# A change to a kernel

A Trainium2 kernel in raw Bass. Each change is traced through the code before it is run; then its result is given, and at the end why.

## The inputs

From the reference program:

~~~python
kernel_name = 'mk_lm_tower_d1_tok_ids1024_r4_27d7bc'
~~~

The reference program's inputs, by name, type and shape:

~~~text
x: int32 [16, 512]
L0_tok_emb_0: float32 [5000, 256]
L0_tok_proj_0: float32 [256, 256]
L0_tok_emb_1: float32 [5000, 64]
L0_tok_proj_1: float32 [256, 64]
L0_tok_emb_2: float32 [15000, 16]
L0_tok_proj_2: float32 [256, 16]
L0_tok_emb_3: float32 [7000, 4]
L0_tok_proj_3: float32 [256, 4]
L0_attn_ln1_w: float32 [256]
L0_attn_ln1_b: float32 [256]
L0_attn_Wqk: float32 [64, 256]
L0_attn_bqk: float32 [64]
L0_attn_Wv: float32 [512, 256]
L0_attn_bv: float32 [512]
L0_attn_Wg: float32 [512, 256]
L0_attn_bg: float32 [512]
L0_attn_Wo: float32 [256, 512]
L0_attn_bo: float32 [256]
L0_attn_ln2_w: float32 [256]
L0_attn_ln2_b: float32 [256]
L0_attn_gamma: float32 [4, 64]
L0_attn_beta: float32 [4, 64]
L0_attn_pos_emb: float32 [65]
L0_ffn_w_router: float32 [256]
L0_ffn_W1: float32 [256, 1024]
L0_ffn_b1: float32 [1024]
L0_ffn_W2: float32 [1024, 256]
L0_ffn_b2: float32 [256]
~~~

## The kernel

This version passes the check below. Parts that the changes do not touch are left out, as marked.

~~~python
from contextlib import ExitStack
import numpy as np
import concourse.bass as bass
from concourse import mybir
ALU = mybir.AluOpType
ACT = mybir.ActivationFunctionType
AX = mybir.AxisListType
F32 = mybir.dt.float32
F32R = mybir.dt.float32r
I32 = mybir.dt.int32
P = 128
BATCHES, SEQ = 16, 512
TILES = SEQ // P
# ... lines 14 to 17 left out
D, DC = 256, 2
QK, GROUP, MAX_REL = 64, 64, 32
H, HC = 512, 4
# ... lines 21 to 30 stand in the diff
    ctx = ExitStack()
    with ctx:
        def sb(name, shape, dt=F32):
            return ctx.enter_context(nc.sbuf_tensor(name, shape, dt))
        def sem(name):
            return ctx.enter_context(nc.semaphore(name))
# ... lines 37 to 44 left out
        w_2 = pair("w_2", [P, FC, D])
# ... lines 46 to 50 left out
        early = sb("early", [P, n - sum(w for _, w in LATE)])
        late = sb("late", [P, sum(w for _, w in LATE)])
        def const(name):
# ... lines 54 to 60 stand in the diff
        rel_row = sb("rel_row", [1, 2 * GROUP])
        pos_row = sb("pos_row", [1, MAX_REL + 1])
        bv_rows, bo_rows, b2_rows = (sb(name, [P, 512], F32R) for name in ("bv_rows", "bo_rows", "b2_rows"))
        ones = sb("ones", [P, P], F32R)
        all_rows = sb("all_rows", [P, 3, D])
        ln2w_all, ln2b_all, router_all = (all_rows[:, i, :] for i in range(3))
# ... lines 67 to 75 left out
        zT = pair("zT", [P, DC, SEQ])
# ... lines 77 to 82 left out
        gate = sb("gate", [P, HC, SEQ])
        qk_act = gate[:, 0:2, :]
        x2 = gate[:, 2:4, :].rearrange("p a (b d) -> p (a b) d", d=D)
        scaled = sb("scaled", [P, 2, SEQ])
        heads = sb("heads", [P, 2, SEQ])
# ... lines 88 to 91 left out
        lq = [sb(name, [P, SEQ], F32R) for name in ("lq_hi_hi", "lq_hi_lo")]
        v_or_gated = pair("v_or_gated", [P, HC, SEQ])
# ... lines 94 to 97 left out
        sel = sb("sel", [P, SLOT_TILES, REC])
        junk = sb("junk", [P, SEQ])
# ... lines 100 to 106 stand in the diff
        ys = pair("ys", [P, DC, TOP])
        act = sb("act", [P, 2, 2 * TOP])
        hid = pair("hid", [P, FC // 2, 2 * TOP])
        final = sb("final", [P, SLOT_TILES, D])
        ps = ctx.enter_context(nc.psum_tensor("ps", [P, 8, 512], F32))
        rel_dram = nc.dram_tensor("rel_scratch", [GROUP, 2 * GROUP], F32, kind="Internal").ap()
        by_rank = nc.dram_tensor("by_rank", [SEQ, REC], F32, kind="Internal").ap()
# ... lines 114 to 118 left out
        for name, per in dict(
# ... lines 120 to 122 left out
            z=4, zT_ps=4, zT_hi=2, zT_lo=2,
            qk_ps=1, qk=3, scaled=4, rope=6, lq_hi=3, lq_lo=1,
            v_ps=4, v=4, v_hi=4, v_lo=4, gate_ps=4, gate=4,
# ... lines 126 to 132 stand in the diff
            PER[name] = per
            sems[name] = sem("s_" + name)
        gathered = [sem(f"s_gathered{t}") for t in range(TILES)]
        s_stored = sem("s_stored")
        s_scattered = sem("s_scattered")
        s_sel = sem("s_sel")
        s_final_put = sem("s_final_put")
        s_token_rows = sem("s_token_rows")
        s_const = sem("s_const")
# ... lines 142 to 147 stand in the diff
        s_cast = sem("s_cast")
        s_pool_set = sem("s_pool_set")
        s_set = sem("s_set")
        s_stage = {k: sem("s_stage_" + k) for k in ("proj", "qk", "v", "g", "o", "w1", "w2")}
        s_raw_used = sem("s_raw_used")
        s_scaled = sem("s_wscaled")
        s_bias = sem("s_bias")
        s_whi = sem("s_whi")
        s_wlo = sem("s_wlo")
        def after(eng, name, b, k=None):
            per = PER[name]
            k = per - 1 if k is None else k
            if isinstance(b, int) and b < 0:
                return
            eng.wait_ge(sems[name], b * per + (k + 1))
# ... lines 163 to 182 left out
        def done(ins, name):
            ins.then_inc(sems[name], 1)
# ... lines 185 to 204 left out
        def tok(t):
            return slice(P * t, P * t + P)
        def half(t):
            return slice(D * (t % 2), D * (t % 2) + D)
# ... lines 209 to 212 left out
        raw_o = sel[:, :, :].rearrange("p k n -> p (k n)")[:, 0:HC * D].rearrange("p (c n) -> p c n", c=HC)
        rec_flat = rec[:, :, :].rearrange("p t n -> p (t n)")
# ... lines 215 to 220 stand in the diff
        N_CONST = 16 * 5
        block = ctx.enter_context(nc.Block())
        @block.sync
        def _(sp):
            sp.dma_start(ids[:, 0:BATCHES * TILES], a["ids"]).then_inc(s_ids, 16)
# ... lines 226 to 231 stand in the diff
                sp.dma_start(dst, a[src]).then_inc(s_const, 16)
            sp.dma_start(raw_v, a["w_v"]).then_inc(s_stage["v"], 16)
            sp.dma_start(raw_g, a["w_g"]).then_inc(s_stage["g"], 16)
            sp.dma_start(all_rows[:, :, :].rearrange("p a n -> p (a n)"), a["rows"].partition_broadcast(P)).then_inc(s_const, 16)
            sp.dma_start(late[:, :], a["late"]).then_inc(s_const, 16)
            sp.dma_start(raw_o, a["w_o"]).then_inc(s_stage["o"], 16)
            for c in range(DC):
                sp.dma_start(raw_1[c], a["w_w1"][:, c:c + 1, :]).then_inc(s_stage["w1"], 16)
            sp.wait_ge(s_rel_row, 3)
            sp.dma_start(rel_dram, rel_row[0:1, :].unsqueeze(1).to_broadcast([1, GROUP, 2 * GROUP])).then_inc(s_rel_dram, 16)
            sp.wait_ge(s_rel_dram, 16)
            for g in range(2):
                rows_back = bass.AP(rel_dram.tensor, GROUP - 1, [[2 * GROUP - 1, GROUP], [1, GROUP]])
                sp.dma_start(rel_bias[GROUP * g:GROUP * g + GROUP, :], rows_back).then_inc(s_rel, 16)
            sp.wait_ge(s_wlo, SPLIT["w1"])
            for i in range(2):
                sp.dma_start(raw_2[i], a["w_w2"][:, bass.ts(i, FC // 2), :]).then_inc(s_stage["w2"], 16)
            def store_base(b):
                after(sp, "base", b)
                sp.dma_start(out[bass.ds(b * SEQ, SEQ), :].rearrange("(t p) d -> p t d", p=P), base).then_inc(s_stored, 16)
            def load_selected(b):
# ... lines 253 to 255 left out
                apart(sp, *waits)
                sp.dma_start(sel[:, :, :], by_rank[0:TOP, :].rearrange("(k p) n -> p k n", p=P)).then_inc(s_sel, 16)
            store_base(0)
            load_selected(0)
            with sp.Fori(1, BATCHES) as b:
                store_base(b)
                load_selected(b)
            sp.wait_ge(s_stored, 16 * BATCHES)
            sp.wait_ge(s_final_put, 16 * SLOT_TILES * BATCHES)
        @block.gpsimd
        def _(pool):
# ... lines 267 to 310 left out
            def scatter(b):
                after(pool, "base", b)
                after(pool, "slot", b)
                after(pool, "weight", b)
                done(pool.tensor_copy(rec[:, :, TOKEN].bitcast(I32), token_rows[:, bass.ds(b * TILES, TILES)]), "token")
                after_apart(pool, ("token", b, 0))
                for t in range(TILES):
                    pool.indirect_dma_start(
                        by_rank, bass.IndirectOffsetOnAxis(ap=slot[:, t:t + 1].bitcast(mybir.dt.uint32), axis=0),
                        rec[:, t, :], None,
                    ).then_inc(s_scattered, 16)
            def put_final(b):
                apart(pool, (s_stored, (b + 1) * 16), (s_sel, (b + 1) * 16), (sems["final"], (b + 1) * SLOT_TILES))
                for k in range(SLOT_TILES):
                    pool.indirect_dma_start(
                        out, bass.IndirectOffsetOnAxis(ap=sel[:, k, TOKEN:TOKEN + 1].bitcast(mybir.dt.uint32), axis=0),
                        final[:, k, :], None,
                    ).then_inc(s_final_put, 16)
# ... lines 329 to 333 left out
            def step(b, first=False, second=False, last=False):
# ... lines 335 to 343 left out
                if not first and not second:
                    put_final(b - 2)
# ... lines 346 to 350 left out
                if last:
# ... lines 352 to 354 left out
            step(0, first=True)
            step(1, second=True)
            with pool.Fori(2, BATCHES - 1) as b:
                step(b)
            step(BATCHES - 1, last=True)
            put_final(BATCHES - 2)
            root(2, BATCHES - 1)
            add_base(BATCHES - 1)
            scatter(BATCHES - 1)
            put_final(BATCHES - 1)
        @block.scalar
        def _(sc):
            def split_hi(k, w, raw):
# ... lines 368 to 378 left out
            def switch_table(function):
                sc.activation(table_probe[:, 1:2], table_probe[:, 0:1], function)
            def take_h(b, p):
# ... lines 382 to 384 left out
                done(sc.activation(h[:, 2 * p:2 * p + 2, :], ps[:, 1, :].rearrange("p (t n) -> p t n", t=2),
                                   ACT.Copy, scale=float(D ** 0.5)), "h")
            def make_z(b, p):
                after(sc, "shift0", b)
                for t in (2 * p, 2 * p + 1):
                    item(sc, "zT_ps", b, t - 2)
                    done(sc.activation(z[:, t % 2, :], h[:, t, :], ACT.Identity, bias=shift[0][:, t:t + 1],
                                       scale=rstd[0][:, t:t + 1]), "z")
            def make_y(b, p):
# ... lines 394 to 396 left out
                for t in (2 * p, 2 * p + 1):
                    done(sc.activation(y[:, t, :], x2[:, t, :], ACT.Identity, bias=shift[2][:, t:t + 1],
                                       scale=rstd[2][:, t:t + 1]), "y")
            def zT_hi(b, p):
                after(sc, "zT_ps", b, 2 * p + 1)
                after(sc, "gate_ps", b - 1)
                done(sc.activation(
                    zT[0][:, :, D * p:D * p + D].rearrange("p c (t x) -> p t c x", x=P),
                    ps[:, p, :].rearrange("p (t c x) -> p t c x", t=2, c=DC), ACT.Copy), "zT_hi")
            def take_qk(b):
                after(sc, "qk_ps", b)
                after(sc, "gated_lo", b - 1)
                done(sc.activation(qk_act[:, 0, :], ps[:, 0, :], ACT.Silu, bias=b_qk), "qk")
                for here, there in ((slice(0, QK), slice(QK, P)), (slice(QK, P), slice(0, QK))):
                    done(sc.activation(qk_act[here, 1, :], ps[there, 0, :], ACT.Silu, bias=b_qk[there, :]), "qk")
            def scale_heads(b, p):
                for j in range(2):
# ... lines 414 to 418 left out
                    done(sc.activation(scaled[:, j, :], qk_act[:, j, :], ACT.Identity,
                                       bias=head_bias[:, 2 * p + j:2 * p + j + 1],
                                       scale=head_gain[:, 2 * p + j:2 * p + j + 1]), "scaled")
            def take_v(b, ts):
                for t in ts:
                    after(sc, "v_ps", b, t)
                    after(sc, "out_ps", b - 1)
                    done(sc.activation(v[:, t, :], ps[:, 2 + t % 2, :], ACT.Silu), "v")
            def take_gate(b, e):
                after(sc, "gate_ps", b, e)
                if e < 2:
                    after(sc, "scaled", b)
                else:
                    after(sc, "base", b - 1)
                done(sc.activation(gate[:, e, :], ps[:, e % 2, :], ACT.Silu, bias=b_g[:, e:e + 1]), "gate")
            def take_ys(b):
                after(sc, "ys_ps", b)
                done(sc.activation(ys[0][:, :, :], ps[:, 7, :].rearrange("p (c n) -> p c n", c=DC), ACT.Copy), "ys_hi")
            def gelu(b, g):
                after(sc, "ff1_ps", b, g)
                item(sc, "hid_lo", b, g - 2)
                for f in (2 * g, 2 * g + 1):
                    done(sc.activation(act[:, g % 2, TOP * (f % 2):TOP * (f % 2) + TOP], ps[:, 5 + 2 * (g % 2), half(f)],
                                       ACT.Gelu_apprx_tanh, bias=b_1[:, f:f + 1]), "act")
            def hid_hi(b, g):
                after(sc, "act", b, 2 * g + 1)
                after(sc, "ff2_ps", b - 1, g)
                done(sc.activation(hid[0][:, g, :], act[:, g % 2, :], ACT.Copy), "hid_hi")
# ... lines 447 to 451 left out
            def v_hi(b, ts):
                for t in ts:
                    after(sc, "v", b, t)
                    after(sc, "wo_ps", b - 1)
                    done(sc.activation(v_split[0][:, t, :], v[:, t, :], ACT.Copy), "v_hi")
# ... lines 457 to 460 left out
            def lq_hi(b):
                after(sc, "rope", b, 2)
                after(sc, "out_ps", b - 1)
                for o in (lq[0][0:QK, :], lq[0][QK:P, :], lq[1][0:QK, :]):
                    done(sc.activation(o, heads[0:QK, 0, :], ACT.Copy), "lq_hi")
# ... lines 466 to 468 left out
                done(sc.activation(kv[0][:, :], ps[:, 3, :], ACT.Copy), "kv_hi")
                done(sc.activation(kv[1][QK:P, :], ps[0:QK, 3, :], ACT.Copy), "kv_hi")
# ... lines 471 to 477 stand in the diff
            rows_hi(0, 1)
            take_h(0, 0)
# ... lines 480 to 483 left out
            switch_table(ACT.Silu)
            make_z(0, 0)
            make_z(0, 1)
            zT_hi(0, 0)
            zT_hi(0, 1)
# ... lines 489 to 492 left out
            def step(b, first=False, second=False, last=False):
                more = not last
# ... lines 495 to 497 left out
                v_hi(b, (0, 1))
# ... lines 499 to 502 left out
                if first:
                    split_hi("o", w_o, raw_o)
                    sc.wait_ge(s_stage["w1"], 16 * DC)
# ... lines 506 to 513 stand in the diff
                take_gate(b, 2)
                take_lk(b)
# ... lines 516 to 522 stand in the diff
                if more:
                    rows_hi(b + 1, 1)
                gated_hi(b, 0)
                if more:
                    rows_hi(b + 1, 2)
                    take_h(b + 1, 0)
                gated_hi(b, 1)
# ... lines 530 to 540 stand in the diff
                        sc.activation(w_2[0][:, bass.ts(i, FC // 2), :], raw_2[i], ACT.Copy).then_inc(s_whi, 1)
# ... lines 542 to 565 stand in the diff
                step(b)
            step(BATCHES - 1, last=True)
# ... lines 568 to 570 left out
            take_ys(BATCHES - 1)
            for g in range(FC // 2):
                gelu(BATCHES - 1, g)
                hid_hi(BATCHES - 1, g)
        @block.vector
        def _(ve):
            ve.memset(ids[:, BATCHES * TILES:], VOCAB).then_inc(s_set, 1)
            ve.wait_ge(s_ids, 16)
            ve.tensor_scalar(ids[:, 0:BATCHES * TILES], ids[:, 0:BATCHES * TILES].bitcast(mybir.dt.uint32),
                             float(VOCAB), None, ALU.min).then_inc(s_cast, 1)
# ... lines 581 to 587 stand in the diff
            def split_half_lo(k, i, w, raw):
                ve.wait_ge(s_whi, SPLIT[k] - 1 + i)
                ve.tensor_tensor(w[1], raw, f32(w[0]), ALU.subtract).then_inc(s_wlo, 1)
            def split_row(rows_, raw, before_):
                ve.tensor_copy(rows_[0:1, :], raw).then_inc(s_bias, 1)
                ve.wait_ge(s_bias, before_ + 1)
                ve.tensor_tensor(rows_[32:33, :], raw, f32(rows_[0:1, :]), ALU.subtract).then_inc(s_bias, 1)
            def scale_weight(k, raw):
                ve.wait_ge(s_raw_used, 1 + ("qk", "g", "v").index(k))
                for c in range(DC):
                    ve.tensor_scalar(raw[:, c, :], raw[:, c, :], ln1_w[:, c:c + 1], None, ALU.mult).then_inc(s_scaled, 1)
# ... lines 599 to 604 left out
            def root_arg(i, b, scale, add):
                after(ve, f"mv{i}", b)
                after(ve, f"rstd{i}", b - 1)
                if i != 1:
                    after(ve, f"shift{i}", b - 1)
                    ve.tensor_scalar(neg_mean[i][:, :], mv[i][:, :, 0], -1.0, None, ALU.mult)
                done(ve.tensor_scalar(arg[i][:, :], mv[i][:, :, 1], scale, add, ALU.mult, ALU.add), f"arg{i}")
            def rows_lo(b, t):
                after(ve, "rows_hi", b, t)
                done(ve.tensor_tensor(rowsT[1][:, t % 2, :], ps[:, 0, 0:EC * P], f32(rowsT[0][:, t % 2, :]),
                                      ALU.subtract), "rows_lo")
# ... lines 616 to 620 left out
            def zT_lo(b, p):
                after(ve, "zT_hi", b, p)
                o = zT[1][:, :, D * p:D * p + D].rearrange("p c (t x) -> p t c x", x=P)
                hi = f32(zT[0][:, :, D * p:D * p + D]).rearrange("p c (t x) -> p t c x", x=P)
                done(ve.tensor_tensor(o, ps[:, p, :].rearrange("p (t c x) -> p t c x", t=2, c=DC), hi,
                                      ALU.subtract), "zT_lo")
            def rope(b, p):
                after(ve, "scaled", b, 2 * p)
                after(ve, "quad_ps", b - 1)
                after(ve, "lkT_ps", b - 1)
                done(ve.tensor_tensor(heads[:, p, :], scaled[:, 0, :], cos, ALU.mult), "rope")
                after(ve, "scaled", b, 2 * p + 1)
# ... lines 633 to 635 left out
            def split_lq(b):
                after(ve, "lq_hi", b)
                done(ve.tensor_tensor(lq[1][QK:P, :], heads[0:QK, 0, :], f32(lq[0][0:QK, :]), ALU.subtract), "lq_lo")
            def take_ys(b):
                after(ve, "ys_hi", b)
                done(ve.tensor_tensor(ys[1][:, :, :], ps[:, 7, :].rearrange("p (c n) -> p c n", c=DC), f32(ys[0][:, :, :]),
                                      ALU.subtract), "ys_lo")
            def split_hidden(b, g):
                after(ve, "hid_hi", b, g)
                done(ve.tensor_tensor(hid[1][:, g, :], act[:, g % 2, :], f32(hid[0][:, g, :]), ALU.subtract), "hid_lo")
            def result(b):
                after(ve, "ff2_ps", b)
                sel_loaded(ve, b)
                final_put(ve, b - 1)
                for k in range(SLOT_TILES):
                    done(ve.scalar_tensor_tensor(final[:, k, :], ps[:, 6, half(k)], sel[:, k, WEIGHT:WEIGHT + 1],
                                                 sel[:, k, D:2 * D], ALU.mult, ALU.add), "final")
            def take_lk(b):
                after(ve, "lk_hi", b)
                done(ve.tensor_tensor(lk[:, :, 1, :], ps[:, 3, 0:TILES * QK].rearrange("p (t c) -> p t c", c=QK),
                                      f32(lk[:, :, 0, :]), ALU.subtract), "lk_lo")
            def take_quad(b):
                after(ve, "quad_ps", b)
                blocks = [slice(GROUP * g, GROUP * g + GROUP) for g in range(2)]
                for g, r in enumerate(blocks):
                    done(ve.scalar_tensor_tensor(
                        pre[r, :, :], ps[r, 2, :].rearrange("p (t x) -> p t x", x=P)[:, :, r], 1.0 / GROUP,
                        rel_bias[r, :].unsqueeze(1).to_broadcast([GROUP, TILES, GROUP]), ALU.mult, ALU.add), "pre")
                after(ve, "out_ps", b - 1)
                for g, r in enumerate(blocks):
                    after(ve, "pre", b, g)
                    done(ve.scalar_tensor_tensor(attnT[r, :, r], pre[r, :, :], 0.0, pre[r, :, :],
                                                 ALU.max, ALU.mult), "attn")
            def split_kv(b):
                after(ve, "kv_hi", b)
                done(ve.tensor_tensor(kv[1][0:QK, :], ps[0:QK, 3, :], f32(kv[0][0:QK, :]), ALU.subtract), "kv_lo")
            def take_out(b, e):
                after(ve, "out_ps", b, e)
                after(ve, "gate", b, e)
                done(ve.tensor_tensor(gate[:, e, :], ps[:, 2 if e % 2 == 0 else 4, :], gate[:, e, :], ALU.mult), "prod")
                after(ve, "gated_hi", b, e)
                done(ve.tensor_tensor(gated[1][:, e, :], gate[:, e, :], f32(gated[0][:, e, :]), ALU.subtract), "gated_lo")
            def wo_stats(b, p):
                after(ve, "wo_ps", b, p)
                normal_stats(1, b, p, lambda t: ps[:, 3 + p, half(t)])
                if p == 1:
                    root_arg(1, b, 1.0, EPS)
            def tail2(b, p, between=None):
                after(ve, "rstd1", b)
                after(ve, "h_plus", b)
                for t in (2 * p, 2 * p + 1):
                    done(ve.scalar_tensor_tensor(x2[:, t, :], ps[:, 3 + p, half(t)], mv[1][:, t, 0:1], ln2w_all,
                                                 ALU.subtract, ALU.mult), "t2")
                for t in (2 * p, 2 * p + 1):
                    after(ve, "t2", b, t)
                    done(ve.scalar_tensor_tensor(x2[:, t, :], x2[:, t, :], rstd[1][:, t:t + 1], h_plus[:, t, :],
                                                 ALU.mult, ALU.add), "h2")
                if between:
                    between()
                after(ve, "h2", b, 2 * p + 1)
                normal_stats(2, b, p, lambda t: x2[:, t, :])
                if p == 1:
                    root_arg(2, b, 1.0, EPS)
            def scores(b, p):
                after(ve, "tanh", b - 1)
# ... lines 701 to 726 stand in the diff
            def make_weight(b):
                after(ve, "tanh", b)
# ... lines 729 to 736 stand in the diff
            h_stats(0, 0)
            scale_weight("qk", raw_qk)
            ve.tensor_tensor(b_qk, b_qk, ps[:, 3, 0:1], ALU.add).then_inc(s_bias, 1)
# ... lines 740 to 754 left out
            zT_lo(0, 0)
            zT_lo(0, 1)
            ve.tensor_tensor(b_g, b_g, ps[:, 4, 0:HC], ALU.add).then_inc(s_bias, 1)
# ... lines 758 to 764 stand in the diff
            ve.wait_ge(s_pool_set, 4)
            ve.wait_ge(s_rel, 16 * 2)
            def step(b, first=False, second=False, last=False):
                more = not last
                rope(b, 0)
                if first:
# ... lines 771 to 778 stand in the diff
                rope(b, 1)
# ... lines 780 to 796 stand in the diff
                take_out(b, 0)
                if more:
                    rows_lo(b + 1, 2)
                take_out(b, 1)
                if more:
# ... lines 802 to 827 stand in the diff
                tail2(b, 1)
            step(0, first=True)
            step(1, second=True)
# ... lines 831 to 842 stand in the diff
            result(BATCHES - 1)
        @block.tensor
        def _(pe):
            def bias_products(k):
                pe.wait_ge(s_stage[k], 16)
                if k == "qk":
                    for c in range(DC):
                        m = pe.matmul(ps[:, 3, 0:1], raw_qk[:, c, :], ln1_b[:, c:c + 1], start=(c == 0), stop=(c == 1))
                if k == "g":
                    for e in range(HC):
                        for c in range(DC):
                            m = pe.matmul(ps[:, 4, e:e + 1], raw_g[:, c, tok(e)], ln1_b[:, c:c + 1],
                                          start=(c == 0), stop=(c == 1))
                if k == "v":
                    for c in range(DC):
                        m = pe.matmul(ps[0:1, 5, :], ln1_b[:, c:c + 1], raw_v[:, c, :], start=(c == 0), stop=(c == 1))
                m.then_inc(s_raw_used, 1)
            def rows_T(b, t):
# ... lines 861 to 865 left out
                for c in range(EC):
                    m = pe.transpose(ps[:, 0, tok(c)], rows[:, t, tok(c)], ident)
                done(m, "rowsT_ps")
            def embed_mm(b, t):
                after(pe, "rows_lo", b, t)
                if t == 0:
                    after(pe, "gate", b - 1)
                if t == 2:
                    after(pe, "h", b, 0)
                for c in range(EC):
                    m = mm3(pe, ps[:, 1, half(t)], both(rowsT, lambda x: x[:, t % 2, tok(c)]),
                            both(w_proj, lambda x: x[:, c, :]), c == 0, c == EC - 1)
                if t % 2:
                    done(m, "h_ps")
            def z_T(b, p):
                after(pe, "rows_lo", b)
                after(pe, "h", b)
                for t in (2 * p, 2 * p + 1):
                    after(pe, "z", b, t)
                    for c in range(DC):
                        m = pe.transpose(ps[:, t // 2, D * (t % 2) + P * c:D * (t % 2) + P * c + P],
                                         z[:, t % 2, tok(c)], ident)
                    done(m, "zT_ps")
# ... lines 889 to 914 left out
            def selected_T(b):
                sel_loaded(pe, b)
                after(pe, "act", b - 1)
                for c in range(DC):
                    for k in range(SLOT_TILES):
                        m = pe.transpose(ps[:, 7, TOP * c + P * k:TOP * c + P * k + P], sel[:, k, tok(c)], ident)
                done(m, "ys_ps")
            def ff1(b, g):
                if g == 0:
                    after(pe, "ys_hi", b)
                    after(pe, "ys_lo", b)
                if g >= 2:
                    after(pe, "act", b, 2 * g - 3)
                for f in (2 * g, 2 * g + 1):
                    for c in range(DC):
                        m = mm3(pe, ps[:, 5 + 2 * (g % 2), half(f)], both(w_1, lambda x: x[:, c, tok(f)]),
                                both(ys, lambda x: x[:, c, :]), c == 0, c == 1)
                done(m, "ff1_ps")
            def ff2(b, gs):
                for g in gs:
                    after(pe, "hid_lo", b, g)
                    if g == 0:
                        after(pe, "final", b - 1)
                        pe.matmul(ps[:, 6, :], ones[:, :], b2_rows[:, :], start=True, stop=False, skip_group_check=True)
                    for f in (2 * g, 2 * g + 1):
                        for k in range(SLOT_TILES):
                            slots = slice(TOP * (f % 2) + P * k, TOP * (f % 2) + P * k + P)
                            for i, j in ((0, 0), (1, 0), (0, 1)):
                                m = pe.matmul(ps[:, 6, half(k)], hid[i][:, g, slots], w_2[j][:, f, :],
                                              start=False, stop=(f == FC - 1 and j == 1),
                                              skip_group_check=True)
                    done(m, "ff2_ps")
            def quad(b):
                after(pe, "rope", b)
                after(pe, "v", b)
                for t in range(TILES):
                    m = pe.matmul(ps[:, 2, tok(t)], heads[QK:P, 1, tok(t)], heads[QK:P, 0, tok(t)],
                                  start=True, stop=True)
                done(m, "quad_ps")
                for t in range(TILES):
                    m = pe.transpose(ps[:, 3, QK * t:QK * t + QK], heads[0:QK, 1, tok(t)], ident[0:QK, 0:QK])
                done(m, "lkT_ps")
# ... lines 957 to 965 left out
            def outs(b, e):
                bank = 2 if e % 2 == 0 else 4
                if e == 1:
                    after(pe, "rank", b - 1)
                if e == 0:
                    after(pe, "kv_lo", b)
                    after(pe, "lq_lo", b)
                    after(pe, "attn", b)
                if e >= 2:
                    after(pe, "prod", b, e - 2)
                for i in range(2):
                    pe.matmul(ps[:, bank, :], kv[i][:, tok(e)], lq[i][:, :], start=(i == 0), stop=False,
                              skip_group_check=True)
                for t in range(TILES):
                    m = pe.matmul(ps[:, bank, tok(t)], v[:, t, tok(e)], attnT[:, t, :],
                                  start=False, stop=True, skip_group_check=True)
                done(m, "out_ps")
            def project(b, p):
                after(pe, "gated_lo", b)
                pe.matmul(ps[:, 3 + p, :], ones[:, :], bo_rows[:, :], start=True, stop=False, skip_group_check=True)
                for t in (2 * p, 2 * p + 1):
                    for e in range(HC):
                        m = mm3(pe, ps[:, 3 + t // 2, half(t)], both(gated, lambda x: x[:, e, tok(t)]),
                                both(w_o, lambda x: x[:, e, :]), False, e == HC - 1, shared=True)
                    if t % 2:
                        done(m, "wo_ps")
            def score_row(b):
                after(pe, "score", b)
                after(pe, "t2", b)
                for t in range(TILES):
                    m = pe.transpose(ps[:, 4, tok(t)], score[:, t:t + 1].to_broadcast([P, P]), ident)
                done(m, "srow_ps")
# ... lines 998 to 1000 left out
            pe.wait_ge(s_wlo, SPLIT["proj"])
            embed_mm(0, 0)
            rows_T(0, 1)
            bias_products("qk")
            embed_mm(0, 1)
            rows_T(0, 2)
            bias_products("g")
            embed_mm(0, 2)
            rows_T(0, 3)
            embed_mm(0, 3)
            bias_products("v")
            z_T(0, 0)
            z_T(0, 1)
            pe.wait_ge(s_wlo, SPLIT["qk"])
            def step(b, first=False, second=False, last=False):
                more = not last
# ... lines 1017 to 1029 stand in the diff
                if not first and not second:
                    ff2(b - 2, (2, 3))
                gates(b, 0)
# ... lines 1033 to 1040 stand in the diff
                kvs(b)
                if more:
                    embed_mm(b + 1, 0)
                    rows_T(b + 1, 1)
                outs(b, 0)
                if more:
                    embed_mm(b + 1, 1)
                    rows_T(b + 1, 2)
                outs(b, 1)
                if more:
# ... lines 1051 to 1060 stand in the diff
                    ff1(b - 1, 1)
                if first:
                    pe.wait_ge(s_wlo, SPLIT["o"])
                    pe.wait_ge(s_bias, 9)
# ... lines 1065 to 1083 stand in the diff
                ff1(BATCHES - 1, g)
            ff2(BATCHES - 1, range(FC // 2))
def constants():
    half = QK // 2
    inv = (np.float32(10000.0) ** (-np.arange(half, dtype=np.float32) / np.float32(half))).astype(np.float32)
    ang = (np.arange(SEQ, dtype=np.float32)[:, None] * inv[None, :]).astype(np.float32)
    sin, cos = np.sin(ang).T, np.cos(ang).T
    return {
        "cos": np.concatenate([cos] * 4).astype(np.float32),
        "sin": np.concatenate([-sin, sin, sin, -sin]).astype(np.float32),
        "ident": np.eye(P, dtype=np.float32),
        "before": (np.arange(P)[None, :] < np.arange(P)[:, None]).astype(np.float32),
    }
def kernel(**inputs):
# ... lines 1098 to 1115 left out
    def by_head(x):
        q, lq, k, lk = x
        cols = []
        for lin, quad in ((lq, q), (lk, k)):
            cols += [np.concatenate([lin, swap(quad)]), np.concatenate([swap(lin), quad])]
        return np.ascontiguousarray(np.stack(cols, 1))
    bqk = g["L0_attn_bqk"]
    columns = {
        "ln1_w": column(g["L0_attn_ln1_w"], DC),
        "ln1_b": column(g["L0_attn_ln1_b"], DC),
        "b_qk": column(np.concatenate([bqk, swap(bqk)]), 1),
        "b_g": column(g["L0_attn_bg"], HC),
        "b_1": column(g["L0_ffn_b1"], FC),
        "head_gain": by_head(g["L0_attn_gamma"]),
        "head_bias": by_head(g["L0_attn_beta"]),
        **constants(),
    }
    def side_by_side(names):
        return np.ascontiguousarray(np.concatenate([columns[name] for name, _ in names], 1))
    arrays = {
        "ids": np.ascontiguousarray(g["x"].reshape(-1, P).T),
        "token_rows": np.ascontiguousarray(np.arange(BATCHES * SEQ, dtype=np.int32).reshape(-1, P).T),
# ... lines 1138 to 1142 left out
        "w_o": rows_of(g["L0_attn_Wo"].T, HC),
        "w_w1": rows_of(g["L0_ffn_W1"], DC),
# ... lines 1145 to 1150 stand in the diff
        "rows": np.concatenate([g["L0_attn_ln2_w"], g["L0_attn_ln2_b"], g["L0_ffn_w_router"].reshape(-1)]),
        "pos": g["L0_attn_pos_emb"][:MAX_REL + 1].reshape(1, -1),
# ... lines 1153 to 1156 left out
    out = nc.dram_tensor("out_0", (BATCHES * SEQ, D), F32, kind="ExternalOutput").ap()
    build(nc, aps, out)
    r = run_bass_kernel_spmd(nc, [{"in_" + k: x for k, x in arrays.items()}], core_ids=[0])
    return r.results[0]["out_0"].reshape(BATCHES, SEQ, D)
~~~

## The check

Each version is built for the chip and then run in the instruction-level simulator with its race detector on. The run must end, and the outputs must be finite and agree with the reference within bounds. A version can fail by a data race, a semaphore race, a deadlock, NaN or inf, wrong values, a read of memory that it has not written, or a refusal by the build. The simulator fills memory that was never written with NaN and refuses most reads of bytes that still belong to an earlier tile. The race detector takes semaphore waits and drains, with what follows from them, as order. Queue order serves between TensorE's matmuls and transposes, except in the row-tile case below; on another engine it does not order a compute instruction's write after an earlier compute instruction's read, whatever the distance. It also counts as data races, when nothing orders them, two engines on one PSUM bank and 32-partition quadrant, reads included; two matmuls from different row tiles of one tiling mode into one bank and quadrant; and two Pool instructions in which different Q7 cores both read or both write the same 16 partitions, the cores being counted from each operand's start partition. A wait on an engine's compute instruction covers its earlier compute instructions. Most reads of SBUF or PSUM bytes last written under another tensor's name are refused, padding included.

## Change 1, to the kernel above

~~~diff
--- before.py
+++ after.py
@@ -21,10 +21,12 @@
 F, FC = 1024, 8
 TOP = 256
 EPS = 1e-5
+TINY = 2.0 ** -126
+SCORE_SCALE = 2.0 ** 24
 SLOT_TILES = TOP // P
 WEIGHT, TOKEN = 2 * D, 2 * D + 1
 REC = 2 * D + 2
-LATE = [("before", P), ("cos", SEQ), ("sin", SEQ)]
+LATE = [("cos", SEQ), ("sin", SEQ)]
 COLUMNS = [("ident", P), ("head_gain", 4), ("head_bias", 4), ("ln1_w", DC), ("ln1_b", DC),
            ("b_qk", 1), ("b_g", HC), ("b_1", FC)] + LATE
 def build(nc, a, out):
@@ -54,7 +56,7 @@
             c = cols[name]
             k = early.shape[1]
             return early[:, c] if c.stop <= k else late[:, c.start - k:c.stop - k]
-        ident, head_gain, head_bias, ln1_w, ln1_b, b_qk, b_g, b_1, before, cos, sin = (
+        ident, head_gain, head_bias, ln1_w, ln1_b, b_qk, b_g, b_1, cos, sin = (
             const(name) for name, _ in COLUMNS)
         rel_bias = sb("rel_bias", [P, GROUP])
         table_probe = sb("table_probe", [1, 2])
@@ -100,7 +102,7 @@
         junk8 = junk[:, :].bitcast(mybir.dt.uint8)
         pre = junk[:, 0:TILES * GROUP].rearrange("p (t x) -> p t x", x=GROUP)
         score = sb("score", [P, TILES])
-        counts = sb("counts", [P, TILES, 3])
+        ties = sb("ties", [P, 2 * SEQ - P], mybir.dt.bfloat16)
         rank = sb("rank", [P, TILES])
         slot = sb("slot", [P, TILES], I32)
         half_tanh = sb("half_tanh", [P, TILES])
@@ -126,7 +128,7 @@
             lkT_ps=1, lk_hi=1, lk_lo=1, quad_ps=1, pre=2, attn=2,
             kv_ps=4, kv_hi=2, kv_lo=1, out_ps=4, prod=4, gated_hi=4, gated_lo=4,
             wo_ps=2, t2=4, h2=4, y=4, score=4, base=4,
-            srow_ps=1, count=11, rank=1, slot=1, tanh=1, weight=1, token=1,
+            srow_ps=1, rank=4, slot=1, tanh=1, weight=1, token=1,
             ys_ps=1, ys_hi=1, ys_lo=1,
             ff1_ps=4, act=8, hid_hi=4, hid_lo=4, ff2_ps=4, final=2, ids=1,
         ).items():
@@ -142,6 +144,7 @@
         s_pos = sem("s_pos")
         s_ids = sem("s_loaded_ids")
         s_early = sem("s_early")
+        s_before = sem("s_before")
         s_rel_row = sem("s_rel_row")
         s_rel_dram = sem("s_rel_dram")
         s_rel = sem("s_rel")
@@ -215,6 +218,7 @@
         rec_half = [rec_flat[:, REC * 2 * i:REC * 2 * i + F] for i in range(2)]
         raw_1 = [x.rearrange("p (c n) -> p c n", c=1) for x in rec_half]
         raw_2 = [x.rearrange("p (c n) -> p c n", c=FC // 2) for x in rec_half]
+        before = scaled[:, 0, 0:P]
         bv_raw = junk[0:1, :]
         bo_raw, b2_raw = (h_plus[0:1, i:i + 2, :].rearrange("p a n -> p (a n)") for i in (0, 2))
         SPLIT = dict(proj=1, qk=2, v=3, g=4, o=5, w1=7, w2=9)
@@ -226,6 +230,7 @@
             sp.dma_start(raw_proj, a["w_proj"]).then_inc(s_stage["proj"], 16)
             sp.dma_start(early[:, :], a["early"]).then_inc(s_early, 16)
             sp.dma_start(token_rows[:, :], a["token_rows"]).then_inc(s_token_rows, 16)
+            sp.dma_start(before, a["before"]).then_inc(s_before, 16)
             sp.dma_start(pos_row[:, :], a["pos"]).then_inc(s_pos, 16)
             sp.dma_start(raw_qk, a["w_qk"]).then_inc(s_stage["qk"], 16)
             for dst, src in ((bv_raw, "b_v"), (bo_raw, "b_o"), (b2_raw, "b_2")):
@@ -471,7 +476,7 @@
             def router_tanh(b):
                 after(sc, "score", b)
                 after(sc, "weight", b - 1)
-                done(sc.activation(half_tanh[:, :], score[:, :], ACT.Tanh, scale=0.5), "tanh")
+                done(sc.activation(half_tanh[:, :], score[:, :], ACT.Tanh, scale=0.5 / SCORE_SCALE), "tanh")
             sc.wait_ge(s_pool_set, 4)
             split_hi("proj", w_proj, raw_proj)
             rows_hi(0, 0)
@@ -506,8 +511,9 @@
                     for c in range(DC):
                         sc.activation(w_1[0][:, c:c + 1, :], raw_1[c], ACT.Copy).then_inc(s_whi, 1)
                 take_v(b, (2, 3))
+                v_hi(b, (2, 3))
+                lq_hi(b)
                 take_gate(b, 0)
-                v_hi(b, (2, 3))
                 take_gate(b, 1)
                 if not first:
                     router_tanh(b - 1)
@@ -516,7 +522,6 @@
                 take_gate(b, 3)
                 if more:
                     rows_hi(b + 1, 0)
-                lq_hi(b)
                 take_kv(b)
                 if not first:
                     switch_table(ACT.Gelu_apprx_tanh)
@@ -530,11 +535,17 @@
                 if more:
                     rows_hi(b + 1, 3)
                 gated_hi(b, 2)
-                if not first:
-                    take_ys(b - 1)
-                if more:
+                if more:
+                    if not first:
+                        take_ys(b - 1)
                     take_h(b + 1, 1)
                 gated_hi(b, 3)
+                if last:
+                    take_ys(b - 1)
+                    for g in range(FC // 2):
+                        gelu(b - 1, g)
+                        hid_hi(b - 1, g)
+                    return
                 if first:
                     sc.wait_ge(s_stage["w2"], 16 * 2)
                     for i in range(2):
@@ -542,24 +553,20 @@
                 if not first:
                     gelu(b - 1, 0)
                     hid_hi(b - 1, 0)
-                if more:
-                    make_z(b + 1, 0)
+                make_z(b + 1, 0)
                 if not first:
                     gelu(b - 1, 1)
                     hid_hi(b - 1, 1)
-                if more:
-                    zT_hi(b + 1, 0)
-                    make_z(b + 1, 1)
+                zT_hi(b + 1, 0)
+                make_z(b + 1, 1)
                 if not first:
                     gelu(b - 1, 2)
                     hid_hi(b - 1, 2)
-                if more:
-                    zT_hi(b + 1, 1)
-                if not first:
                     gelu(b - 1, 3)
+                zT_hi(b + 1, 1)
+                switch_table(ACT.Silu)
+                if not first:
                     hid_hi(b - 1, 3)
-                if more:
-                    switch_table(ACT.Silu)
             step(0, first=True)
             step(1, second=True)
             with sc.Fori(2, BATCHES - 1) as b:
@@ -581,7 +588,8 @@
             for rows_ in (bv_rows, bo_rows, b2_rows):
                 ve.memset(f32(rows_[:, :]), 0.0).then_inc(s_set, 1)
             ve.memset(f32(ones[:, :]), 1.0).then_inc(s_set, 1)
-            ve.memset(counts[:, :, :], 0.0).then_inc(s_set, 1)
+            ve.memset(ties[:, 0:SEQ - P], -TINY).then_inc(s_set, 1)
+            ve.memset(ties[:, SEQ:], 0.0).then_inc(s_set, 1)
             def split_lo(k, w, raw):
                 ve.wait_ge(s_whi, SPLIT[k])
                 ve.tensor_tensor(w[1][:, :, :], raw, f32(w[0][:, :, :]), ALU.subtract).then_inc(s_wlo, 1)
@@ -701,26 +709,17 @@
                 for t in (2 * p, 2 * p + 1):
                     after(ve, "y", b, t)
                     item(ve, "score", b, t - 2)
-                    done(ve.tensor_tensor_reduce(junk[:, half(t)], y[:, t, :], router_all, 1.0, 0.0,
-                                                 ALU.mult, ALU.add, score[:, t:t + 1]), "score")
+                    done(ve.scalar_tensor_tensor(junk[:, half(t)], y[:, t, :], SCORE_SCALE, router_all, ALU.mult, ALU.mult,
+                                                 accum_out=score[:, t:t + 1]), "score")
             def count_higher(b, ts):
                 after(ve, "srow_ps", b)
+                after(ve, "slot", b - 1)
                 for t in ts:
-                    s = score[:, t:t + 1]
-                    from_t = ps[:, 4, P * t:SEQ]
-                    room = [junk8[:, SEQ * i:SEQ * i + SEQ] for i in (t % 2, 2 + t % 2)]
-                    if t >= 2:
-                        after(ve, "count", b, (1, 4)[t - 2])
-                    done(ve.tensor_scalar(room[0][:, P * t:SEQ], from_t, s, 0.0, ALU.is_gt, ALU.add,
-                                          accum_out=counts[:, t, 0:1]), "count")
-                    if t:
-                        done(ve.tensor_scalar(room[0][:, 0:P * t], ps[:, 4, 0:P * t], s, 0.0, ALU.is_ge, ALU.add,
-                                              accum_out=counts[:, t, 1:2]), "count")
-                    done(ve.scalar_tensor_tensor(room[1][:, 0:P], ps[:, 4, tok(t)], s, before, ALU.is_equal,
-                                                 ALU.mult, accum_out=counts[:, t, 2:3]), "count")
-            def make_rank(b):
-                after(ve, "count", b)
-                done(ve.tensor_reduce(rank[:, :], counts[:, :, :], AX.X, ALU.add), "rank")
+                    room = junk8[:, SEQ * t:SEQ * t + SEQ]
+                    earlier = ties[:, SEQ - P - P * t:2 * SEQ - P - P * t]
+                    done(ve.scalar_tensor_tensor(room, ps[:, 4, :], score[:, t:t + 1], earlier, ALU.subtract, ALU.is_gt,
+                                                 accum_out=rank[:, t:t + 1]), "rank")
+            def make_slot(b):
                 after(ve, "rank", b)
                 scattered(ve, b - 1)
                 done(ve.tensor_copy(slot[:, :], rank[:, :]), "slot")
@@ -729,8 +728,10 @@
                 scattered(ve, b - 1)
                 done(ve.tensor_scalar(rec[:, :, WEIGHT], half_tanh[:, :], 0.5, 0.5, ALU.mult, ALU.add), "weight")
             ve.wait_ge(s_early, 16)
+            ve.wait_ge(s_before, 16)
             ve.tensor_scalar(head_gain[0:QK, 2:4], head_gain[0:QK, 2:4], 1.0 / SEQ, None, ALU.mult).then_inc(s_set, 1)
             ve.tensor_scalar(head_bias[0:QK, 2:4], head_bias[0:QK, 2:4], 1.0 / SEQ, None, ALU.mult).then_inc(s_set, 1)
+            ve.tensor_scalar(ties[:, SEQ - P:SEQ], before, -TINY, None, ALU.mult).then_inc(s_set, 1)
             split_lo("proj", w_proj, raw_proj)
             rows_lo(0, 0)
             rows_lo(0, 1)
@@ -758,7 +759,7 @@
             ve.wait_ge(s_const, N_CONST)
             ve.tensor_tensor(bv_raw, bv_raw, ps[0:1, 5, :], ALU.add).then_inc(s_bias, 1)
             ve.wait_ge(s_bias, 3)
-            ve.wait_ge(s_set, 8)
+            ve.wait_ge(s_set, 10)
             split_row(bv_rows, bv_raw, 3)
             split_lo("v", w_v, raw_v)
             split_lo("g", w_g, raw_g)
@@ -771,8 +772,6 @@
                     split_row(bo_rows, bo_raw, 5)
                     split_row(b2_rows, b2_raw, 7)
                     split_lo("o", w_o, raw_o)
-                if not first and not second:
-                    result(b - 2)
                 if not first:
                     scores(b - 1, 0)
                     scores(b - 1, 1)
@@ -780,17 +779,19 @@
                 if first:
                     for c in range(DC):
                         split_half_lo("w1", c, both(w_1, lambda x: x[:, c:c + 1, :]), raw_1[c])
-                if not first:
-                    count_higher(b - 1, (0, 1, 2))
+                split_lq(b)
+                if not first and not second:
+                    result(b - 2)
+                if not first:
+                    count_higher(b - 1, (0, 1))
                 take_lk(b)
                 if not first:
-                    count_higher(b - 1, (3,))
-                    make_rank(b - 1)
+                    count_higher(b - 1, (2, 3))
+                    make_slot(b - 1)
                     make_weight(b - 1)
                 if more:
                     rows_lo(b + 1, 0)
                 take_quad(b)
-                split_lq(b)
                 split_kv(b)
                 if more:
                     rows_lo(b + 1, 1)
@@ -802,26 +803,34 @@
                     h_stats(b + 1, 0)
                     rows_lo(b + 1, 3)
                 take_out(b, 2)
-                if not first:
-                    take_ys(b - 1)
-                if more:
+                if more:
+                    if not first:
+                        take_ys(b - 1)
                     h_stats(b + 1, 1)
                 take_out(b, 3)
                 if first:
                     for i in range(2):
                         split_half_lo("w2", i, both(w_2, lambda x: x[:, bass.ts(i, FC // 2), :]), raw_2[i])
+                if last:
+                    wo_stats(b, 0)
+                    take_ys(b - 1)
+                    wo_stats(b, 1)
+                    tail2(b, 0)
+                    split_hidden(b - 1, 0)
+                    tail2(b, 1)
+                    for g in (1, 2, 3):
+                        split_hidden(b - 1, g)
+                    return
                 if not first:
                     split_hidden(b - 1, 0)
                 wo_stats(b, 0)
                 if not first:
                     split_hidden(b - 1, 1)
-                if more:
-                    zT_lo(b + 1, 0)
+                zT_lo(b + 1, 0)
                 wo_stats(b, 1)
                 if not first:
                     split_hidden(b - 1, 2)
-                if more:
-                    zT_lo(b + 1, 1)
+                zT_lo(b + 1, 1)
                 tail2(b, 0)
                 if not first:
                     split_hidden(b - 1, 3)
@@ -831,12 +840,12 @@
             with ve.Fori(2, BATCHES - 1) as b:
                 step(b)
             step(BATCHES - 1, last=True)
-            result(BATCHES - 2)
             scores(BATCHES - 1, 0)
             scores(BATCHES - 1, 1)
             count_higher(BATCHES - 1, range(TILES))
-            make_rank(BATCHES - 1)
+            make_slot(BATCHES - 1)
             make_weight(BATCHES - 1)
+            result(BATCHES - 2)
             take_ys(BATCHES - 1)
             for g in range(FC // 2):
                 split_hidden(BATCHES - 1, g)
@@ -1017,13 +1026,11 @@
                 qk(b)
                 if first:
                     pe.wait_ge(s_bias, 5)
-                    pe.wait_ge(s_set, 8)
+                    pe.wait_ge(s_set, 10)
                     pe.wait_ge(s_wlo, SPLIT["v"])
                 vs(b, (0, 1))
-                if second:
-                    pe.wait_ge(s_wlo, SPLIT["w2"])
                 if not first and not second:
-                    ff2(b - 2, (0, 1))
+                    ff2(b - 2, (1,))
                 if first:
                     pe.wait_ge(s_wlo, SPLIT["g"])
                 vs(b, (2, 3))
@@ -1033,8 +1040,8 @@
                 gates(b, 1)
                 if not first:
                     score_row(b - 1)
+                quad(b)
                 gates(b, 2)
-                quad(b)
                 gates(b, 3)
                 if more:
                     rows_T(b + 1, 0)
@@ -1051,10 +1058,18 @@
                     embed_mm(b + 1, 2)
                     rows_T(b + 1, 3)
                 outs(b, 2)
-                if not first:
+                if last:
+                    outs(b, 3)
+                    project(b, 0)
+                    project(b, 1)
                     selected_T(b - 1)
-                if more:
-                    embed_mm(b + 1, 3)
+                    for g in range(FC // 2):
+                        ff1(b - 1, g)
+                    ff2(b - 1, range(FC // 2))
+                    return
+                if not first:
+                    selected_T(b - 1)
+                embed_mm(b + 1, 3)
                 outs(b, 3)
                 if not first:
                     ff1(b - 1, 0)
@@ -1065,19 +1080,20 @@
                 project(b, 0)
                 if not first:
                     ff1(b - 1, 2)
-                if more:
-                    z_T(b + 1, 0)
+                z_T(b + 1, 0)
                 project(b, 1)
                 if not first:
                     ff1(b - 1, 3)
-                if more:
-                    z_T(b + 1, 1)
+                z_T(b + 1, 1)
+                if second:
+                    pe.wait_ge(s_wlo, SPLIT["w2"])
+                if not first:
+                    ff2(b - 1, (0,))
             step(0, first=True)
             step(1, second=True)
             with pe.Fori(2, BATCHES - 1) as b:
                 step(b)
             step(BATCHES - 1, last=True)
-            ff2(BATCHES - 2, range(FC // 2))
             score_row(BATCHES - 1)
             selected_T(BATCHES - 1)
             for g in range(FC // 2):
@@ -1145,6 +1161,7 @@
         "w_w2": rows_of(g["L0_ffn_W2"], FC),
         "early": side_by_side(COLUMNS[:-len(LATE)]),
         "late": side_by_side(LATE),
+        "before": columns["before"],
         "b_v": g["L0_attn_bv"].reshape(1, H),
         "b_o": np.tile(g["L0_attn_bo"], 2).reshape(1, 2 * D),
         "b_2": np.tile(g["L0_ffn_b2"], 2).reshape(1, 2 * D),
~~~

### Trace

**Step 1. Hunks in order.**
- Constants: TINY and SCORE_SCALE are new; `before` leaves LATE and COLUMNS.
- `counts` [P,4,3] goes; `ties` [P,896] bf16 arrives.
- PER: `count` goes, `rank` becomes 4. `s_before` is new.
- `before = scaled[:, 0, 0:P]`, filled by its own sync DMA.
- Tanh scale is divided by 2^24.
- Scalar: `v_hi(2,3)` and `lq_hi` move ahead of the gates; the last step gets its own tail with take_ys, gelu and hid_hi; later steps reorder zT_hi, gelu 3 and the table switch.
- Vector: two memsets of `ties` replace that of `counts`; scores and counting are rewritten (junk, score, rank, bank 4); the `ties` middle is made from `before`; s_set thresholds go 8 to 10.
- Vector step: `split_lq` moves up, `result(b - 2)` moves behind scores, rope and split_lq; the last step gets its own tail.
- Vector epilogue: `result(BATCHES - 2)` moves behind scores, counts, slot and weight of batch 15.
- Tensor: ff2 is redistributed, quad moves ahead of gates 2, the last step gets its own tail, and the epilogue ff2(14) goes.
- Host: the `before` array is added.

**Step 2. Does the new comparison give the same rank?** The test is `(row - s) > earlier`. The window for t is `ties[:, 384-128t : 896-128t]`, 512 columns. At t=0 it holds the `before` block and then zeros; at t=3 it holds 384 columns of -TINY and then the `before` block. A tie gives 0 > -2^-126, true, exactly for earlier tokens. A negative difference of at least 2^-126 stays false. -2^-126 is a normal bf16 value. Scaling by 2^24 is exact in this range, and the tanh scale undoes it. The values hold.

**Step 3. Are the operands legal?** The counting instruction has one PSUM tensor (bank 4), one SBUF tensor and a [P,1] scalar, and writes uint8 to SBUF. The Trainium skill's PSUM page allows VectorE at most one tensor input from PSUM; the pointer scalar does not count. All start at partition 0.

**Step 4. s_set count.** ids 1, three row buffers make 4, ones 5, `ties` memsets 7, head_gain 8, head_bias 9, `ties` middle 10. The two printed waits of 10 agree. Any wait in the omitted lines cannot be checked.

**Step 5. `before` inside `scaled`.** The vector read comes after `ve.wait_ge(s_before, 16)` and ahead of `split_lo("proj", ...)`. PE waits `s_wlo` for SPLIT["qk"] before `qk(0)`, and take_qk follows qk_ps. The scalar write of `scaled` reads qk_act, hence follows take_qk, so that s_wlo wait orders it after the read. Whether an omitted raw buffer lies in `scaled` is not printed.

**Step 6. junk, rank and bank 4.** Rooms are bytes 512t to 512t+511, disjoint, 2048 bytes in all. Earlier score writes are covered: srow_ps follows `after(pe, "score", b)`. The `pre` writes in take_quad come after make_slot's `after(ve, "rank", b)`, which now means all four. Overwriting rank waits for slot of b-1. PE's `outs(b, 1)` waits rank of b-1, count 4(b-1)+4, before it writes bank 4.

**Step 7. lq moved earlier.** `lq_hi(b)` needs rope item 2, from rope(b,0), and out_ps of b-1; both precede it without the gates. The gates' scaled wait puts scale_heads ahead as well. split_lq waits lq_hi, so PE's earlier reads of lq are over. quad before gates 2 needs rope and v only, both independent of gates 2. No cycle shows there.

**Step 8. ff2 distribution.** Step 1 ends with `ff2(0,(0,))`; step 2 runs g=1 and then (2,3) of batch 0. Step 14 ends with `ff2(13,(0,))`; step 15 runs 1, 2, 3 of batch 13 and then all of batch 14. Its g=0 waits final(13), total 28, produced by `result(b - 2)` at b=15. Each part appears once, and the waits are reachable.

**Step 9. Who needs final(14), and when?** After its last step the vector queue now runs:
`scores(15,0)`, `scores(15,1)`, `count_higher`, `make_slot`, `make_weight`, then `result(14)`.
Before the change `result(14)` stood first. The pool queue is unchanged:
`step(BATCHES - 1, last=True)`, `put_final(BATCHES - 2)`, `root(2, BATCHES - 1)`, `add_base`, `scatter`.
put_final(14) takes `(sems["final"], (b + 1) * SLOT_TILES)`, which is 30. At the end of vector step 15 the count is 28, since that step issued result(13). The missing two come only from result(14).

**Step 10. Can result(14) be reached without the pool?** It stands behind scores(15,0), whose `after(ve, "y", b, t)` needs y of batch 15. The scalar make_y reads `shift[2]` and `rstd[2]` for that batch. The printed producer of that normalisation is `root(2, BATCHES - 1)`, which stands behind put_final(14) on the pool. make_y's own wait is in omitted lines, but y must use batch 15's rstd, and the pool tail issues that root once, there.

**Step 11. The cycle.** Pool put_final(14) waits final = 30; final waits for the vector to pass scores(15,0); scores waits y(15); y waits root(2,15); root stands behind put_final(14). make_slot and make_weight also precede result, but the queue is stuck before them. No other engine adds to `final`: result is the only `done(..., "final")` printed. The old order released the pool first. The cycle closes on every schedule.

**Step 12. Middle steps.** `result(b - 2)` there is also behind scores(b-1), while pool `put_final(b - 2)` follows omitted lines 335 to 343. If those hold root(2,b-1), a middle step runs; if not, the hang merely comes in step 2. Either way the epilogue remains.

**Step 13. Weighing.** Ranking arithmetic, operands, counts and buffer reuse show no fault. The one certain fault is the epilogue cycle between the vector and pool queues over final(14) and root(2,15). A race report in unseen lines is only possible. The forecast is a deadlock.

Verdict before the run: it deadlocks (chance of passing: 4 in 100).

### Result

The version deadlocked.

~~~text
DeadlockException: Deadlock detected!
simulate(): machine quiescent with 5 timeline(s) still parked — deadlock:
  Core 0: PL waits for DVE, DVE waits for ACT, ACT waits for PL.
  The program has branches, so an instruction said to be still to come may never run.
  Core 0: PL is stuck at I-488 (RegisterMove, just before kernel.py:330): s_final (Sem169) is 28 and must be >= 30. DVE I-2083 (TensorScalarPtr, kernel.py:659) would add 1, but comes 18 instructions after I-2056, where DVE is stuck; 3 more instructions would add to it.
  Core 0: DVE is stuck at I-2056 (EventSemaphore, just before kernel.py:712): s_y (Sem152) is 60 and must be >= 61. ACT I-1203 (Activation, kernel.py:403) would add 1, but comes 1 instruction after I-1202, where ACT is stuck; 3 more instructions would add to it.
  Core 0: ACT is stuck at I-1202 (EventSemaphore, just before kernel.py:403): s_shift2 (Sem119) is 15 and must be >= 16. PL I-497 (TensorTensor, kernel.py:298) would add 1, but comes 6 instructions after I-488, where PL is stuck.
  Core 0: SP is stuck at I-3703 (FusedRegOps, just before kernel.py:256): s_base (Sem154) is 60 and must be >= 64. PL I-501 (TensorTensor, kernel.py:309) would add 1, but comes 8 instructions after I-488, where PL is stuck; 3 more instructions would add to it.
  Core 0: PE is stuck at I-3569 (EventSemaphore, just before kernel.py:1005): s_score (Sem153) is 60 and must be >= 64. DVE I-2057 (TensorScalarPtr, kernel.py:712) would add 1, but comes 1 instruction after I-2056, where DVE is stuck; 3 more instructions would add to it.
~~~

## Trying a fix

Step 11 found this cycle: PL has `s_final` at 28 and needs 30, DVE has `s_y` at 60 and needs 61, ACT has `s_shift2` at 15 and needs 16. `result(BATCHES - 2)` must precede `scores(BATCHES - 1, 0)`, keeping the pool's ordering of `put_final` before `add_base`.

~~~diff
--- before.py
+++ after.py
@@ -841,4 +841,5 @@
                 step(b)
             step(BATCHES - 1, last=True)
+            result(BATCHES - 2)
             scores(BATCHES - 1, 0)
             scores(BATCHES - 1, 1)
@@ -846,5 +847,4 @@
             make_slot(BATCHES - 1)
             make_weight(BATCHES - 1)
-            result(BATCHES - 2)
             take_ys(BATCHES - 1)
             for g in range(FC // 2):
~~~

`result(14)` needs `ff2_ps` of batch 14, which the tensor queue now produces inside its last step from `hid_lo` values already issued by vector step 15. It then brings `final` to 30, so the pool reaches `root(2, 15)`. Counts and buffers stay the same. The middle steps were passed with `final` at 28. The remaining risk is a race or wrong value in the tail that the deadlock hid. Chance of passing: 88 in 100.

The patched version passed the check.

The run confirms that the epilogue ends and that no race or wrong value hid behind the hang; the patched version was not run on a chip. The patch cures the fault. It gives up the later place of `result(BATCHES - 2)` in the epilogue, while the middle steps keep theirs. Another place to mend is the pool tail, with `put_final(BATCHES - 2)` behind `root(2, BATCHES - 1)`.

## Why change 1 failed

The deciding rule, from the code and the message, is that each queue issues in order and a wait holds everything behind it. Before the change, `result(BATCHES - 2)` stood ahead of `scores(BATCHES - 1, 0)` and so released the pool's `put_final(BATCHES - 2)`. A chip would be harmed too: the Trainium skill's page on debugging hangs names an unsatisfiable set of semaphore waits as a cause of hangs.

The trace in hindsight. The forecast of a deadlock was right, and steps 9 to 11 decided it. Step 10 partly rested on left-out lines, since the wait inside `make_y` is not printed; the message settles it with `s_shift2` at 15 of 16. Step 12 left the middle steps open; `s_final` at 28 and `s_y` at 60 show that they ran through to the epilogue. The doubt in step 5, whether an omitted raw buffer lies in `scaled`, is settled only as far as the patched version, which keeps `before` there, passed the check.

To carry over. When a producer call is moved later on one queue, list every wait that it now stands behind, and follow each to its source, checking that no source stands behind the consumer of the moved call. Do this separately for the epilogue, whose order on each queue is written apart from the loop.
